# A change to a kernel

A Trainium2 kernel in raw Bass. Each change is traced through the code before it is run; then its result is given, and at the end why.

## The inputs

From the reference program:

~~~python
kernel_name = 'mk_vit_tower_cls_d1_tok_img1024_r4_720e75'
~~~

The reference program's inputs, by name, type and shape:

~~~text
x: float32 [32, 3, 96, 96]
cls_tok: float32 [1, 1, 256]
L0_tok_W: float32 [256, 768]
L0_tok_b: float32 [256]
L0_tok_pos_embd: float32 [1, 36, 256]
L0_attn_Wq: float32 [256, 256]
L0_attn_Wk: float32 [256, 256]
L0_attn_Wv: float32 [256, 256]
L0_attn_Wo: float32 [256, 256]
L0_attn_Wg1: float32 [256, 16]
L0_attn_Wg2: float32 [16, 256]
L0_attn_ln_w: float32 [256]
L0_attn_ln_b: float32 [256]
L0_ffn_gate_weight: float32 [32, 256]
L0_ffn_gate_bias: float32 [32]
L0_ffn_w_gate: float32 [32, 256, 128]
L0_ffn_w_up: float32 [32, 256, 128]
L0_ffn_w_down: float32 [32, 128, 256]
L0_ffn_shared_w_gate: float32 [256, 128]
L0_ffn_shared_w_up: float32 [256, 128]
L0_ffn_shared_w_down: float32 [128, 256]
L0_ffn_anchor_w_gate: float32 [16, 256, 64]
L0_ffn_anchor_w_up: float32 [16, 256, 64]
L0_ffn_anchor_w_down: float32 [16, 64, 256]
~~~

## The kernel

This version passes the check below. Parts that the changes do not touch are left out, as marked.

~~~python
from contextlib import ExitStack
import numpy as np
import concourse.bass as bass
from concourse import mybir
F32 = mybir.dt.float32
I32 = mybir.dt.int32
U32 = mybir.dt.uint32
ALU = mybir.AluOpType
ACT = mybir.ActivationFunctionType
AX = mybir.AxisListType
P = 128
D = 256
KC = D // P
IMAGES, PATCHES = 32, 36
SEQ = PATCHES + 1
TOKENS = IMAGES * SEQ
PC = 3 * 16 * 16 // P
HEADS, HD = 16, 16
TT = 3 * SEQ
TP = 112
TILES = [TT] * (IMAGES // 3) + [IMAGES % 3 * SEQ]
NT = len(TILES)
BLOCKS = [[0, 1], [2, 3], [4, 5], [6, 7], [8, 9], [10]]
# ... lines 24 to 26 left out
FIRST = [tiles[0] * TT for tiles in BLOCKS]
# ... lines 28 to 30 left out
EXPERTS, GROUPS, TOPK = 32, 4, 6
GE = EXPERTS // GROUPS
ANCHORS = 16
LISTS = EXPERTS + ANCHORS
CHOICES = TOPK + 1
RANKED = EXPERTS + 2
TAKEN = 2.0 ** 100
ROUTED_SCALE, ANCHOR_ALPHA = 0.2, 0.1
HIDDEN, ANCHOR_HIDDEN = P, P // 2
UP_COLS, ANCHOR_UP_COLS = KC * 2 * HIDDEN, KC * 2 * ANCHOR_HIDDEN
WX, ANCHOR_WX = UP_COLS + D, ANCHOR_UP_COLS + D
ANCHOR_COLS = ANCHORS * ANCHOR_WX
# ... lines 43 to 58 stand in the diff
def build(nc, pt, wt, posr, brow, wqkv, wo, wg1, wg2, lnwb, gwt, gbias, sgu, sd, wx,
          ident_c, cmask_c, turn_c, parity_c, cs_c, before_c, small_c, out):
    with ExitStack() as ctx:
        def sb(name, shape, dt=F32):
            return ctx.enter_context(nc.sbuf_tensor(name, shape, dt))
        def sem(name):
            return ctx.enter_context(nc.semaphore(name))
        W = sb("W", [P, W_COLS])
# ... lines 67 to 105 left out
        bias_rt = sb("bias_rt", [P, EXPERTS])
        w_sgu = sb("w_sgu", [P, KC, D])
        w_sd = sb("w_sd", [P, D])
        ident = sb("ident", [P, P])
        causal = sb("causal", [TT, TT])
        turn = sb("turn", [P, P])
        parity = sb("parity", [P, 2])
# ... lines 113 to 125 stand in the diff
        e_sb = sb("e_sb", [P, 2 * HEADS * TT])
        energy = e_sb[:, :].rearrange("p (u h t) -> p u h t", u=2, h=HEADS)
        stats = sb("stats", [P, 2, 6])
        mv = sb("mv", [P, 3, 2, 2])
        nwt = sb("nwt", [P, 4, 3, 2])
        nwt_i = nwt[:, :, :, :].bitcast(I32)
        sig = sb("sig", [P, 2, EXPERTS])
# ... lines 133 to 143 left out
        base = sb("base", [P, LISTS])
        warm = sb("warm", [P, 1])
        least = sb("least", [P, 2 * GROUPS])
        fifth = sb("fifth", [P, 2])
        magic = sb("magic", [P, 3, 2])
        rnk = sb("rnk", [P, 2, LISTS])
# ... lines 150 to 164 stand in the diff
            at[0] += n
            assert at[0] <= 2 * HEADS * TT
            return v
        G = later(4 * ROW).rearrange("p (u r) -> p u r", u=4)
        GT = later(2 * D).rearrange("p (u k s) -> p u k s", u=2, k=KC)
        S = later(2 * P).rearrange("p (u s) -> p u s", u=2)
# ... lines 171 to 184 stand in the diff
        emb_ps, h_emb, ln_ok, xn_ok, xnT_ps, xnT_ok = (sem("emb_ps"), sem("h_emb"), sem("ln_ok"), sem("xn_ok"),
                                                        sem("xnT_ps"), sem("xnT_ok"))
        qk_ps, qk_ok, v_ps, v_ok, wg_ps, wg_ok = (sem("qk_ps"), sem("qk_ok"), sem("v_ps"), sem("v_ok"), sem("wg_ps"),
                                                  sem("wg_ok"))
        gate_ps, gate_ok, rot_ps, rope_ok, qh_ok = sem("gate_ps"), sem("gate_ok"), sem("rot_ps"), sem("rope_ok"), sem("qh_ok")
        en_ps, en_ok, av_ps, og_ok, sq_ok = sem("en_ps"), sem("en_ok"), sem("av_ps"), sem("og_ok"), sem("sq_ok")
        wo_ps, h2_ok, x2_ok, x2T_ps, x2T_ok = (sem("wo_ps"), sem("h2_ok"), sem("x2_ok"), sem("x2T_ps"), sem("x2T_ok"))
        rt_ps, rt_ok, ch_ok, ch_done, rank_ps, slot_ok = (sem("rt_ps"), sem("rt_ok"), sem("ch_ok"), sem("ch_done"),
                                                          sem("rank_ps"), sem("slot_ok"))
        su_ps, ss_ok, sh_ok, sd_ps, hs_ok = sem("su_ps"), sem("ss_ok"), sem("sh_ok"), sem("sd_ps"), sem("hs_ok")
        wide_ok, fold_ps, bias_ok, fold_ok = sem("wide_ok"), sem("fold_ps"), sem("bias_ok"), sem("fold_ok")
        dchain = sem("dchain")
        ini, ini_d = sem("ini"), sem("ini_d")
        scat, scat_anchor, empty = sem("scat"), sem("scat_anchor"), sem("empty")
        cols_ok, table_ps, table_ok = sem("cols_ok"), sem("table_ps"), sem("table_ok")
        g_ld = [sem(f"g_ld{u}") for u in range(4)]
# ... lines 201 to 227 stand in the diff
        def patch_view(b):
            lo = PC * FIRST[b]
            return patches[:, lo:lo + PC * SIZES[b]].rearrange("p (c t) -> p c t", c=PC)
        def load_chunk(eng, c):
            n = SIZES[0]
            eng.dma_start(w_patch[:, c, :], wt[:, c, :]).then_inc(chunk[c], 16)
            eng.dma_start(patches[:, c * n:(c + 1) * n], pt[:, c * n:(c + 1) * n]).then_inc(chunk[c], 16)
# ... lines 235 to 243 left out
        def _(sp):
            for c in range(0, PC, 2):
                load_chunk(sp, c)
            for dst, src in ((posb, posr), (brow_sb, brow)):
                sp.dma_start(dst[:, :], src).then_inc(ld["first"], 16)
            for dst, src in ((w_g1, wg1), (w_g2, wg2)):
                sp.dma_start(dst[:, :], src).then_inc(ld["gates"], 16)
            for dst, src in ((ident, ident_c), (small, small_c)):
                sp.dma_start(dst[:, :], src).then_inc(ld["consts"], 16)
            def load_patches(b):
                lo = PC * FIRST[b]
                sp.dma_start(patches[:, lo:lo + PC * SIZES[b]], pt[:, lo:lo + PC * SIZES[b]]).then_inc(ld[f"patch{b}"], 16)
            load_patches(1)
            sp.dma_start(w_qkv[:, :, :], wqkv).then_inc(ld["consts"], 16)
            for dst, src in ((turn, turn_c), (parity, parity_c)):
                sp.dma_start(dst[:, :], src).then_inc(ld["consts"], 16)
            sp.dma_start(cossin[:, :, :], cs_c).then_inc(ld["consts"], 16)
            for dst, src in ((w_o, wo), (ln_wb, lnwb), (w_route, gwt), (w_sgu, sgu)):
                sp.dma_start(dst[:, :, :], src).then_inc(ld["rest"], 16)
            for dst, src in ((causal, cmask_c), (before, before_c), (bias_rt, gbias), (w_sd, sd)):
                sp.dma_start(dst[:, :], src).then_inc(ld["rest"], 16)
            for b in range(2, NB):
                load_patches(b)
# ... lines 267 to 276 stand in the diff
            sp.wait_ge(h2_ok, NT)
            for p in range(LATE_PIECES):
                width = -(-(late[2] - late[1]) // LATE_PIECES)
                lo = late[1] + p * width
                hi = min(lo + width, late[2])
                sp.dma_start(W[:, lo:hi], wx[:, lo:hi]).then_inc(ld["late1"], 16)
# ... lines 283 to 290 stand in the diff
                    sp.wait_ge(meta_ok, i - 3)
                else:
                    sp.wait_ge(av_ps, NT)
                row = entry(mybir.EngineType.SP, 1, i, DUMMY_ROW)
# ... lines 295 to 305 stand in the diff
                sp.dma_start(out_v[:, lo:hi, :], h[0:TP, lo:hi, :]).then_inc(out_st, 16)
            sp.wait_ge(out_st, 16 * len(PIECES[-1]))
# ... lines 308 to 321 stand in the diff
                    pool.indirect_dma_start(rows_d, bass.IndirectOffsetOnAxis(ap=slot[0:n, t, j:j + 1], axis=0),
                                            xrow[0:n, t, :], None).then_inc(done, 16)
            half = CHOICES // 2 + 1
            for b, tiles in enumerate(BLOCKS[:-1]):
                pool.wait_ge(slot_ok, b + 1)
                for t in tiles:
                    scatter(t, [0], scat_anchor)
                for t in tiles:
                    scatter(t, range(1, half if t == NT - 2 else CHOICES), scat)
            pool.wait_ge(slot_ok, NB)
# ... lines 332 to 344 stand in the diff
                t, at = BLOCKS[b][i], i * TT
                if b and lo == 0:
                    pe.wait_ge(ld[f"patch{b}"], 16)
                if i == 0 and b and lo == 0:
# ... lines 349 to 358 left out
            def fold():
                pe.wait_ge(ld["rest"], 16 * 8)
                pe.wait_ge(ini, 5)
# ... lines 362 to 368 left out
            def normed_transposes(b):
# ... lines 370 to 372 left out
                for t in BLOCKS[b]:
                    i, at = within(b, t)
# ... lines 375 to 378 left out
            def project_heads(b):
                n = SIZES[b]
                pe.wait_ge(xnT_ok, b + 1)
                for half in range(2):
                    for c in range(KC):
                        lo = half * D + c * P
# ... lines 385 to 388 left out
            def project_values(b):
                for t in BLOCKS[b]:
                    i, at = within(b, t)
# ... lines 392 to 495 left out
            def shared_up(b):
# ... lines 497 to 501 left out
                elif b < 4:
                    pe.wait_ge(en_ok, 4 * NT)
# ... lines 504 to 510 left out
            def shared_down(b):
# ... lines 512 to 516 left out
                for t in BLOCKS[b]:
                    (i, at), n = within(b, t), TILES[t]
                    m = pe.matmul(down_bank(b)[0:n, i * D:(i + 1) * D], s_hid[:, b % 2, at:at + n], w_sd[:, :],
                                  start=True, stop=True)
# ... lines 521 to 529 stand in the diff
                if j == -1:
                    embed(0, 0)
                    embed(0, 1)
                    gate_weights()
# ... lines 534 to 604 left out
            pe.wait_ge(table_ok, 1)
            pe.wait_ge(hs_ok, NB)
            def turn_rows(i, u):
                pe.wait_ge(g_ld[u % 4], (i - u % 4) * 4 + 16)
# ... lines 609 to 643 stand in the diff
                load_chunk(act, c)
            def widen():
                act.wait_ge(ld["rest"], 16 * 8)
                act.wait_ge(ini, 5)
                for k in range(KC):
                    act.activation(w_ow[:, k, :], w_o[:, k, :], ACT.Copy, scale=ln_wb[:, k, 0:1])
# ... lines 650 to 652 left out
            def fold_bias():
                act.wait_ge(fold_ps, 1)
                act.copy(bias_o[:, :], B[3][:, 0:D]).then_inc(bias_ok, 1)
            def normal(dst, src, t, b, w, done):
                n, i = TILES[t], t - BLOCKS[b][0]
                act.activation(dst, src, ACT.Identity, scale=nwt[0:n, 1, w, i:i + 1], bias=nwt[0:n, 3, w, i:i + 1]).then_inc(done, 1)
# ... lines 659 to 664 left out
            def normed_copy(b):
                act.wait_ge(xnT_ps, b + 1)
                act.copy(xnT[:, :, 0:SIZES[b]], two_chunks(B[1], SIZES[b])).then_inc(xnT_ok, 1)
            def qkv_copies(b):
# ... lines 669 to 673 left out
                for t in BLOCKS[b]:
# ... lines 675 to 677 left out
                    act.copy(v_pad[0:n, i, :, 2 * HD:3 * HD], of_pair[:, :, 1, :]).then_inc(v_ok, 1)
            def gate_tanh(b):
                act.wait_ge(gate_ps, b + 1)
                act.activation(gate_th[:, :, 0:SIZES[b]], two_chunks(B[2], SIZES[b]), ACT.Tanh, scale=0.5).then_inc(gate_ok, 1)
            def split_heads(b):
                act.wait_ge(rope_ok, b + 1)
                for odd in range(2):
                    m = act.activation(q_two[:, odd, :, 0:SIZES[b]], qk[:, 0:KC, 0:SIZES[b]], ACT.Copy,
                                       scale=parity[:, odd:odd + 1])
# ... lines 687 to 694 left out
            def second_copy(b):
                act.wait_ge(x2T_ps, b + 1)
                act.copy(x2T[:, :, FIRST[b]:FIRST[b] + SIZES[b]], two_chunks(B[1], SIZES[b])).then_inc(x2T_ok, 1)
# ... lines 698 to 708 left out
            act.wait_ge(ini, 1)
            act.activation(warm[:, :], ones[:, 0:1], ACT.Silu)
            act.wait_ge(wg_ps, 1)
            act.copy(w_gate[:, :, :].rearrange("p k d -> p (k d)"), B[2][:, 0:KC * D]).then_inc(wg_ok, 1)
            for j in range(0, NB + 1):
                _, ahead, mid, last = stage(j)
# ... lines 715 to 745 left out
            def list_weights(i, anchor):
                size = ANCHOR_WX if anchor else WX
                top = (ANCHOR_COLS if anchor else W_COLS) - size
                return W[:, bass.ds(entry(mybir.EngineType.Activation, 0, i, top), size)]
# ... lines 750 to 782 stand in the diff
            def mark(ins):
                count[0] += 1
                ins.then_inc(dchain, 1)
                return count[0]
            def until(n):
                dve.wait_ge(dchain, n)
            def step(ins):
                until(mark(ins))
# ... lines 791 to 817 left out
            def norms(ahead):
                if ahead is not None:
                    dve.wait_ge(xn_ok, BLOCKS[ahead][-1] + 1)
# ... lines 821 to 823 left out
                dve.scalar_tensor_tensor(nwt[:, 3, 1:3, :], mv[:, 1:3, :, 0], -1.0, nwt[:, 1, 1:3, :],
                                         ALU.mult, ALU.mult).then_inc(ln_ok, 1)
            def choose_eight(b):
# ... lines 827 to 831 left out
                ahead, tie = cmp[0:n, 0, 0:k], cmp[0:n, 1, 0:k]
                dve.wait_ge(rt_ok, b + 1)
                step(dve.tensor_tensor(sct, s, bias_rt[0:n, :].unsqueeze(1).to_broadcast([n, k, EXPERTS]), ALU.add))
                for g in range(GROUPS * k):
                    lo = g % GROUPS * GE
# ... lines 837 to 859 left out
            def take_experts(b):
                k, n = len(BLOCKS[b]), TT
                dve.scalar_tensor_tensor(chosen[0:n, 0:k, 0:EXPERTS], swept[0:n, 0:k, 0:EXPERTS], TAKEN,
                                         ones[0:n, 0:k * EXPERTS].rearrange("p (k e) -> p k e", k=k), ALU.is_equal, ALU.mult)
                return mark(dve.tensor_tensor(ai[0:n, 0:k], ti[0:n, 0:k, 2], unit[0:n, 0:k], ALU.logical_shift_right))
            def anchor_number(b):
                k, n = len(BLOCKS[b]), TT
                return mark(dve.tensor_copy(group_of[0:n, 0:k], ai[0:n, 0:k]))
# ... lines 868 to 874 stand in the diff
                dve.wait_ge(ch_ok, b + 1)
                return mark(dve.tensor_tensor(xrow[0:n, t0:t0 + k, D:D + EXPERTS], chosen[0:n, 0:k, 0:EXPERTS],
                                              sig[0:n, 0:k, :], ALU.mult))
            def weight_sums(b):
                t0, k, n = BLOCKS[b][0], len(BLOCKS[b]), TT
                return mark(dve.reduce_sum(wsum[0:n, 0, 0:k], xrow[0:n, t0:t0 + k, D:D + EXPERTS], axis=AX.X))
# ... lines 881 to 886 left out
            def weights(b):
                t0, k, n = BLOCKS[b][0], len(BLOCKS[b]), TT
                w = xrow[0:n, t0:t0 + k, D:D + EXPERTS]
                dve.tensor_tensor(w, w, wsum[0:n, 1, 0:k].unsqueeze(2).to_broadcast([n, k, EXPERTS]),
                                  ALU.mult).then_inc(ch_done, 1)
# ... lines 892 to 946 left out
            def place(b):
# ... lines 948 to 957 left out
                dve.scalar_tensor_tensor(slot[0:TT, t0:t0 + k, :], top_slots[0:TT, 0:k, :], -1.0,
                                         ones[0:TT, 0:8 * k].rearrange("p (k e) -> p k e", k=k),
                                         ALU.add, ALU.mult).then_inc(slot_ok, 1)
                dve.wait_ge(slot_ok, b + 1)
            def embedded(b):
                dve.wait_ge(emb_ps, b + 1)
                t0, k, n = BLOCKS[b][0], len(BLOCKS[b]), TILES[BLOCKS[b][0]]
                dve.tensor_tensor(h[0:n, t0:t0 + k, :], B[0][0:n, 0:k * D].rearrange("p (k d) -> p k d", k=k),
                                  posb[0:n, :].unsqueeze(1).to_broadcast([n, k, D]), ALU.add).then_inc(h_emb, 1)
# ... lines 967 to 975 left out
            def rope(b):
# ... lines 977 to 988 left out
                dve.tensor_tensor(qk[:, :, 0:n], qk[:, :, 0:n], rp[:, :, 0:n], ALU.add).then_inc(rope_ok, 1)
                dve.wait_ge(rope_ok, b + 1)
            def mask_energy(b, t):
                i, n = t - BLOCKS[b][0], TILES[t]
                for r in range(STRIPS):
                    dve.wait_ge(en_ps, 4 * t + r + 1)
                    dve.tensor_tensor(energy[0:n, i, 4 * r:4 * r + 4, 0:n],
                                      B[4 + r][0:n, 0:4 * n].rearrange("p (h t) -> p h t", h=4),
                                      causal[0:n, 0:n].unsqueeze(1).to_broadcast([n, 4, n]),
                                      ALU.mult).then_inc(en_ok, 1)
            def apply_gate(b):
# ... lines 1000 to 1002 left out
                dve.scalar_tensor_tensor(og[:, :, 0:n], gate_th[:, :, 0:n], 1.0,
                                         B[2][:, 0:KC * BT].rearrange("p (c t) -> p c t", c=KC)[:, :, 0:n],
                                         ALU.add, ALU.mult).then_inc(og_ok, 1)
# ... lines 1006 to 1018 left out
            def add_attention(b):
                for t in BLOCKS[b]:
                    i, n = t - BLOCKS[b][0], TILES[t]
                    dve.scalar_tensor_tensor(h[0:n, t, :], B[3 + 4 * i][0:n, 0:D], nwt[0:n, 1, 0, i:i + 1], h[0:n, t, :],
                                             ALU.mult, ALU.add).then_inc(h2_ok, 1)
# ... lines 1024 to 1031 left out
            def shared_mult(b):
# ... lines 1033 to 1036 left out
                dve.tensor_tensor(s_hid[:, b % 2, 0:n], s_gate[:, b % 2, 0:n], up_bank(b)[:, BT:BT + n],
                                  ALU.mult).then_inc(sh_ok, 1)
            def shared_add(b):
# ... lines 1040 to 1042 left out
                dve.tensor_tensor(rows, down_bank(b)[0:n, 0:k * D].rearrange("p (k d) -> p k d", k=k), rows, ALU.add).then_inc(hs_ok, 1)
# ... lines 1044 to 1060 left out
            dve.wait_ge(ini, 5)
            step(dve.tensor_tensor(posb[:, :], posb[:, :], brow_sb[:, :], ALU.add))
            for j in range(-1, NB + 1):
                coming, ahead, mid, last = stage(j)
# ... lines 1065 to 1100 left out
                if 0 < j < NB:
                    norms(ahead)
                if ahead is not None and j > 0:
                    add_bias(ahead)
            shared_mult(2)
# ... lines 1106 to 1174 stand in the diff
                    m = dve.tensor_tensor(h[0:TP, lo:hi, :], h[0:TP, lo:hi, :], sums[:, c, lo:hi, :], ALU.add)
                    if c == CH - 1:
                        m.then_inc(fin_ok, 1)
                if c < CH - 1:
                    step(m)
def host_layout(a):
# ... lines 1181 to 1190 left out
    def lists(gate, up, down):
        n, _, hidden = gate.shape
# ... lines 1193 to 1208 left out
def constants():
    tok = np.arange(TT)
    img, pos = tok // SEQ, tok % SEQ
    causal = ((img[:, None] == img[None]) & (pos[None] >= pos[:, None])).astype(np.float32)
    inv = (1.0 / np.float32(10000.0) ** (np.arange(0, HD, 2, dtype=np.float32) / np.float32(HD))).astype(np.float32)
    ang = np.arange(SEQ).astype(np.float32)[:, None] * inv[None]
    cos, sin = np.cos(ang).T, np.sin(ang).T
    cs = np.stack([np.concatenate([cos, cos], 0), np.concatenate([-sin, sin], 0)], 1)
    cs = np.tile(cs, (P // HD, 1, 1))
    row = np.arange(P)
# ... lines 1219 to 1231 stand in the diff
    import concourse.bacc as bacc
    from concourse.bass_utils import run_bass_kernel_spmd
    nc = bacc.Bacc("TRN2", target_bir_lowering=False, num_devices=1)
    arrays, args = {}, {}
    for name, a in {**host_layout(inputs), **constants()}.items():
# ... lines 1237 to 1243 stand in the diff
    return rows[:TOKENS].reshape(IMAGES, SEQ, D)
~~~

## The check

Each version is built for the chip and then run in the instruction-level simulator with its race detector on. The run must end, and the outputs must be finite and agree with the reference within bounds. A version can fail by a data race, a semaphore race, a deadlock, NaN or inf, wrong values, a read of memory that it has not written, or a refusal by the build. The simulator fills memory that was never written with NaN and refuses most reads of bytes that still belong to an earlier tile.

## Change 1, to the kernel above

~~~diff
--- before.py
+++ after.py
@@ -43,16 +43,37 @@
 W_COLS = EXPERTS * WX + ANCHOR_COLS
 LIST_ROWS = TOKENS
 DUMMY_ROW = LISTS * LIST_ROWS
-ROW = D + LISTS + 1
+ALPHA_COL, TOKEN_COL = D + EXPERTS, D + EXPERTS + 1
+ROW = TOKEN_COL + 1
 ROUTED_TILES = (TOKENS * TOPK + EXPERTS * (P - 1)) // P
-ANCHOR_TILES = (TOKENS + ANCHORS * (P - 1)) // P
+ANCHOR_PACKED = -(-TOKENS // P)
+ANCHOR_TILES = ANCHOR_PACKED + ANCHORS - 1
 XT = ROUTED_TILES + ANCHOR_TILES
 CH = 4
-FILL_ROW = NT * TP
-SUM_ROWS = 11 * P
+RING = D + 1
+SUM_ROWS = NT * TP
+SPARE_ROW = SUM_ROWS + 16
+SUMS = SPARE_ROW + 2 * 96
+LEAD, BODY, TURNS = 16, 12, 7
+FIRST_ROUTED = 9
+def is_anchor(i):
+    return 0 <= i < FIRST_ROUTED or (LEAD <= i < XT and (i - LEAD) % BODY in (2, 8))
+def anchors_before(i):
+    return sum(is_anchor(k) for k in range(i))
+def routed_before(i):
+    return i - anchors_before(i)
+def adds_before(i):
+    return sum(not is_anchor(k) for k in range(i % CH, i, CH))
+def in_turn(fn, u, j):
+    return fn(u) if j is None else j * (fn(u + BODY) - fn(u)) + (2 * fn(u) - fn(u + BODY))
 EARLY_COLS = 19482
+TRI4 = 3 * LISTS
+SMALL = TRI4 + 20
 PIECES = [[(0, NT)], [(0, NT)], [(0, 6), (6, NT)], [(0, 4), (4, 7), (7, 9), (9, 10), (10, NT)]]
-assert FILL_ROW + P <= SUM_ROWS
+LAST_CHAINS = [1, 2, 3, 0]
+assert SUMS % 96 == 0 and SUMS >= SPARE_ROW + P
+assert sum(is_anchor(i) for i in range(XT)) == ANCHOR_TILES
+assert not any(is_anchor(i) for i in range(FIRST_ROUTED, LEAD + 2)) and is_anchor(FIRST_ROUTED - 1)
 LATE_PIECES = 10
 BIG = 3.0e38
 assert CH == 4 == len(PIECES) and XT % CH == 0
@@ -113,13 +134,15 @@
         cossin = sb("cossin", [P, 2, SEQ])
         before = sb("before", [P, P])
         ones = sb("ones", [P, P])
-        small = sb("small", [P, 3 * LISTS + 16 + 2])
-        iota_l, base0, tri4, pcol = (small[:, 0:LISTS], small[:, LISTS:2 * LISTS],
-                                     small[:, 2 * LISTS:2 * LISTS + 16], small[:, 2 * LISTS + 16:2 * LISTS + 17])
-        w_start = small[:, 2 * LISTS + 17:3 * LISTS + 17]
+        small = sb("small", [P, SMALL])
+        of_lists = small[:, 0:3 * LISTS].rearrange("p (q l) -> p q l", q=3)
+        iota_a, base0, tri4 = small[:, LISTS:LISTS + ANCHORS], small[:, 2 * LISTS:3 * LISTS], small[:, TRI4:TRI4 + 16]
+        pcol, number, of_anchor, spare_row = (small[:, TRI4 + 16 + q:TRI4 + 17 + q] for q in range(4))
+        ring = sb("ring", [P, ANCHOR_PACKED * RING])
         h = sb("h", [P, NT, D])
         xrow = sb("xrow", [P, NT, ROW])
-        xrow_i = xrow[:, :, :].bitcast(I32)
+        token_row = sb("token_row", [P, NT + 1], I32)
+        spare = sb("spare", [P, 2, ANCHOR_PACKED])
         x2T = sb("x2T", [P, KC, TOKENS])
         s_gate = sb("s_gate", [P, 2, BT])
         s_hid = sb("s_hid", [P, 2, BT])
@@ -150,15 +173,12 @@
         claimed = sb("claimed", [P, 2, LISTS])
         top_slots = sb("top_slots", [P, 2, 8])
         slot = sb("slot", [P, NT, 8], I32)
-        dups = sb("dups", [P, P])
         wsum = sb("wsum", [P, 2, 2])
-        cnt_i = sb("cnt_i", [P, LISTS], I32)
-        tabf = sb("tabf", [P, 6, LISTS])
-        tcol = sb("tcol", [P, 8])
-        table = sb("table", [1, 3, P], I32)
-        fresh = sb("fresh", [P, P])
+        cnt_i = sb("cnt_i", [P, 2, LISTS], I32)
+        tcol = sb("tcol", [P, 16])
+        table = sb("table", [1, 4, P], I32)
+        valid = turn
         padrow = sb("padrow", [P, ROW])
-        padrow_i = padrow[:, :].bitcast(I32)
         at = [0]
         def later(n):
             v = e_sb[:, at[0]:at[0] + n]
@@ -171,14 +191,16 @@
         H = later(2 * P).rearrange("p (u s) -> p u s", u=2)
         UPW = sb("UPW", [P, 2, UP_COLS])
         Y = later(4 * D).rearrange("p (u s) -> p u s", u=4)
-        G_i = G.bitcast(I32)
+        tabf = e_sb[:, 0:18 * LISTS].rearrange("p (q l) -> p q l", q=18)
+        edges = later(2 * P).rearrange("p (u s) -> p u s", u=2)
         wcol = sb("wcol", [P, XT])
         tok_of = sb("tok_of", [P, XT], I32)
         tok = sb("tok", [P, CH], I32)
+        tok_anchor = sb("tok_anchor", [P, ANCHOR_PACKED], I32)
         sums = W[0:TP, 0:CH * NT * D].rearrange("p (c t d) -> p c t d", c=CH, t=NT)
         B = [ctx.enter_context(nc.psum_tensor(f"B{i}", [P, 512], F32)) for i in range(8)]
         rows_d = nc.dram_tensor("rows_d", [DUMMY_ROW + P, ROW], F32).ap()
-        sums_d = [nc.dram_tensor(f"sums{c}_d", [SUM_ROWS, D], F32).ap() for c in range(CH)]
+        sums_d = [nc.dram_tensor(f"sums{c}_d", [SUMS, D], F32).ap() for c in range(CH)]
         ld = {n: sem(f"ld_{n}") for n in ["first", "gates", "consts", "rest", "lists", "late0", "late1"] +
               [f"patch{b}" for b in range(1, NB)]}
         chunk = [sem(f"chunk{c}") for c in range(PC)]
@@ -201,27 +223,18 @@
         T_ps, gt_ok, U_ps, silu_ok, H_ok, upw_ok, D_ps, Y_ok = (
             sem("T_ps"), sem("gt_ok"), sem("U_ps"), sem("silu_ok"), sem("H_ok"), sem("upw_ok"), sem("D_ps"), sem("Y_ok"))
         added = [sem(f"added{c}") for c in range(CH)]
-        meta_ok = sem("meta_ok")
+        meta_ok, acc_ok, tok_ok, ring_ok, ids_ok = sem("meta_ok"), sem("acc_ok"), sem("tok_ok"), sem("ring_ok"), sem("ids_ok")
         fin_ld = [[sem(f"fin_ld{c}_{q}") for q in range(len(PIECES[c]))] for c in range(CH)]
         fin_ok, out_st = sem("fin_ok"), sem("out_st")
         block = ctx.enter_context(nc.Block())
-        def is_anchor(i, anchor):
-            return i < ANCHOR_TILES if isinstance(i, int) else anchor
         def groups(eng, body):
-            def straight(lo, hi):
-                for i in range(lo, hi):
-                    body(i, i, i < ANCHOR_TILES)
-            def loop(lo, hi, anchor):
-                with eng.Fori(lo // 4, hi // 4) as j:
-                    for u in range(4):
-                        body(4 * j + u, u + 4, anchor)
-            last_anchor = (ANCHOR_TILES - 2) // 4 * 4
-            first_routed = -(-(ANCHOR_TILES + 1) // 4) * 4
-            straight(0, 4)
-            loop(4, last_anchor, True)
-            straight(last_anchor, first_routed)
-            loop(first_routed, XT - 4, False)
-            straight(XT - 4, XT)
+            for i in range(LEAD):
+                body(i, i, None)
+            with eng.Fori(1, TURNS + 1) as j:
+                for q in range(BODY):
+                    body(BODY * j + (LEAD - BODY + q), LEAD + q, j)
+            for i in range(LEAD + BODY * TURNS, XT):
+                body(i, i, None)
         def entry(engine, q, i, top):
             return nc.values_load(table[0:1, q, bass.ds(i, 1)], engines=(engine,), min_val=0, max_val=top,
                                   skip_runtime_bounds_check_because="the table is computed within these bounds")
@@ -267,10 +280,13 @@
             sp.wait_ge(ini, 5)
             sp.dma_start(rows_d[0:DUMMY_ROW, :].rearrange("(l r) n -> r l n", r=LIST_ROWS)[0:P, :, :],
                          padrow[:, :].unsqueeze(1).to_broadcast([P, LISTS, ROW])).then_inc(empty, 16)
+            lo = EXPERTS * LIST_ROWS - P
+            sp.dma_start(rows_d[lo:lo + ANCHORS * LIST_ROWS, :].rearrange("(l r) n -> r l n", r=LIST_ROWS)[0:P, :, :],
+                         padrow[:, :].unsqueeze(1).to_broadcast([P, ANCHORS, ROW])).then_inc(empty, 16)
             sp.dma_start(W[:, 0:late[0]], wx[:, 0:late[0]]).then_inc(ld["lists"], 16)
             for c in range(CH):
-                sp.dma_start(sums_d[c].rearrange("(a p) n -> p a n", p=P),
-                             padrow[:, 0:D].unsqueeze(1).to_broadcast([P, SUM_ROWS // P, D])).then_inc(ini_d, 16)
+                sp.dma_start(sums_d[c].rearrange("(p a) n -> p a n", p=96),
+                             padrow[0:96, 0:D].unsqueeze(1).to_broadcast([96, SUMS // 96, D])).then_inc(ini_d, 16)
             sp.dma_start(rows_d[DUMMY_ROW:DUMMY_ROW + P, :], padrow[:, :]).then_inc(ini_d, 16)
             sp.wait_ge(h_emb, NB)
             sp.dma_start(W[:, late[0]:late[1]], wx[:, late[0]:late[1]]).then_inc(ld["late0"], 16)
@@ -283,8 +299,8 @@
             sp.wait_ge(scat_anchor, 16 * NT)
             sp.wait_ge(ini_d, 16 * (CH + 1))
             sp.wait_ge(table_ok, 1)
-            def load_rows(i, u, anchor):
-                if isinstance(i, int) and i == ANCHOR_TILES:
+            def load_rows(i, u, j):
+                if isinstance(i, int) and i == FIRST_ROUTED:
                     sp.wait_ge(scat, 16 * NT * TOPK)
                 if not isinstance(i, int) or i >= 4:
                     sp.wait_ge(T_ps, i - 3)
@@ -295,11 +311,11 @@
                 sp.dma_start(G[:, u % 4, :], rows_d[bass.ds(row, P), :]).then_inc(g_ld[u % 4], 16)
             groups(sp, load_rows)
             sp.wait_ge(D_ps, XT)
-            for c in range(CH):
-                sp.wait_ge(added[c], 16 * (XT // CH))
-                by_partition = sums_d[c][0:FILL_ROW, :].rearrange("(p t) n -> p t n", t=NT)
-                for q, (lo, hi) in enumerate(PIECES[c]):
-                    sp.dma_start(sums[:, c, lo:hi, :], by_partition[:, lo:hi, :]).then_inc(fin_ld[c][q], 16)
+            for k, c in enumerate(LAST_CHAINS):
+                sp.wait_ge(added[c], 16 * (adds_before(XT + c) + (ANCHOR_PACKED if k == CH - 1 else 0)))
+                by_partition = sums_d[c][1:SUM_ROWS + 1, :].rearrange("(p t) n -> p t n", t=NT)
+                for q, (lo, hi) in enumerate(PIECES[k]):
+                    sp.dma_start(sums[:, k, lo:hi, :], by_partition[:, lo:hi, :]).then_inc(fin_ld[k][q], 16)
             out_v = out.rearrange("(p t) n -> p t n", t=NT)
             for q, (lo, hi) in enumerate(PIECES[-1]):
                 sp.wait_ge(fin_ok, q + 1)
@@ -308,14 +324,18 @@
         @block.gpsimd
         def _(pool):
             pool.memset(ones[:, :], 1.0).then_inc(ini, 1)
-            pool.memset(padrow[:, 0:ROW - 1], 0.0)
-            pool.iota(padrow_i[:, ROW - 1:ROW], pattern=[[0, 1]], base=FILL_ROW, channel_multiplier=1).then_inc(ini, 1)
-            pool.memset(xrow[:, :, D + EXPERTS:D + LISTS], ANCHOR_ALPHA)
-            pool.iota(xrow_i[:, :, ROW - 1], pattern=[[1, NT]], base=0, channel_multiplier=NT).then_inc(ini, 1)
+            pool.memset(padrow[:, 0:TOKEN_COL], 0.0)
+            pool.memset(xrow[:, :, ALPHA_COL:TOKEN_COL], ANCHOR_ALPHA)
+            pool.iota(token_row[:, 0:NT], pattern=[[1, NT]], base=1, channel_multiplier=NT)
+            pool.iota(token_row[:, NT:NT + 1], pattern=[[0, 1]], base=SPARE_ROW, channel_multiplier=1).then_inc(ids_ok, 1)
+            pool.wait_ge(ids_ok, 1)
+            pool.tensor_copy(padrow[:, TOKEN_COL:ROW], token_row[:, NT:NT + 1]).then_inc(ini, 1)
+            pool.tensor_copy(xrow[:, :, TOKEN_COL], token_row[:, 0:NT]).then_inc(ini, 1)
             pool.memset(h[:, :, :], 0.0).then_inc(ini, 1)
             pool.memset(v_pad[:, :, :, :], 0.0).then_inc(ini, 1)
+            pool.memset(ring[:, :], 0.0).then_inc(ring_ok, 1)
             pool.wait_ge(ini, 5)
-            pool.wait_ge(empty, 16)
+            pool.wait_ge(empty, 32)
             def scatter(t, choices, done):
                 n = TILES[t]
                 for j in choices:
@@ -332,13 +352,22 @@
             scatter(NT - 1, [0], scat_anchor)
             for t in (NT - 2, NT - 1):
                 scatter(t, range(half if t == NT - 2 else 1, CHOICES), scat)
-            def add_rows(i, u, anchor):
+            def add_rows(i, u, j):
+                if is_anchor(u):
+                    return
                 c = u % CH
-                pool.wait_ge(Y_ok, i + 1)
+                pool.wait_ge(Y_ok, in_turn(routed_before, u, j) + 1)
                 pool.nop(nofuse=True)
                 pool.indirect_dma_start(sums_d[c], bass.IndirectOffsetOnAxis(ap=tok[:, c:c + 1], axis=0),
                                         Y[:, c, :], None, compute_op=ALU.add).then_inc(added[c], 16)
             groups(pool, add_rows)
+            c = LAST_CHAINS[-1]
+            pool.wait_ge(acc_ok, ANCHOR_TILES)
+            pool.wait_ge(tok_ok, 1)
+            pool.wait_ge(added[c], 16 * adds_before(XT + c))
+            for t in range(ANCHOR_PACKED):
+                pool.indirect_dma_start(sums_d[c], bass.IndirectOffsetOnAxis(ap=tok_anchor[:, t:t + 1], axis=0),
+                                        ring[:, t * RING:t * RING + D], None, compute_op=ALU.add).then_inc(added[c], 16)
         @block.tensor
         def _(pe):
             def embed(b, i, lo=0, hi=PC):
@@ -521,9 +550,10 @@
                 m.then_inc(sd_ps, 1)
             def table_rows():
                 pe.wait_ge(cols_ok, 1)
-                for q in range(3):
-                    pe.matmul(B[6][0:1, q * P:(q + 1) * P], tcol[:, q:q + 1], ident[:, :], start=True, stop=True)
-                pe.matmul(B[6][:, 3 * P:4 * P], ones[:, :], dups[:, :], start=True, stop=True).then_inc(table_ps, 1)
+                for q, column in enumerate((0, 8, 1, 9)):
+                    pe.matmul(B[6][0:1, q * P:(q + 1) * P], tcol[:, column:column + 1], ident[:, :], start=True, stop=True)
+                pe.matmul(B[1][:, 0:2 * P], ones[:, :], edges[:, :, :].rearrange("p a b -> p (a b)"),
+                          start=True, stop=True).then_inc(table_ps, 1)
             for j in range(-1, NB + 1):
                 coming, ahead, mid, last = stage(j)
                 tiles = BLOCKS[mid] if mid is not None else []
@@ -609,35 +639,37 @@
                 for k in range(KC):
                     m = pe.transpose(B[u % 2][:, k * P:(k + 1) * P], G[:, u % 4, k * P:(k + 1) * P], ident[:, :])
                 m.then_inc(T_ps, 1)
-            def up(i, u, anchor):
+            def up(i, u):
                 pe.wait_ge(gt_ok, i + 1)
                 pe.wait_ge(upw_ok, i + 1)
-                parts = 1 if anchor else 2
+                parts = 1 if is_anchor(u) else 2
                 for m in range(parts):
                     for k in range(KC):
                         at = (k * parts + m) * P
                         mm = pe.matmul(B[2 + u % 2][:, m * P:(m + 1) * P], UPW[:, u % 2, at:at + P], GT[:, u % 2, k, :],
                                        start=k == 0, stop=k == KC - 1)
                 mm.then_inc(U_ps, 1)
-            def down(i, u, anchor):
+            def down(i, u):
+                anchor = is_anchor(u)
                 size, at = (ANCHOR_WX, ANCHOR_UP_COLS) if anchor else (WX, UP_COLS)
                 e = entry(mybir.EngineType.PE, 0, i, (ANCHOR_COLS if anchor else W_COLS) - size)
-                if isinstance(i, int) and i == ANCHOR_TILES:
+                if isinstance(i, int) and i == FIRST_ROUTED:
                     pe.wait_ge(ld["late0"], 16)
                     pe.wait_ge(ld["late1"], 16 * LATE_PIECES)
                 pe.wait_ge(H_ok, i + 1)
-                pe.matmul(B[6 + u % 2][:, 0:D], H[:, u % 2, :], W[:, bass.ds(e, size)][:, at:at + D],
+                n = ANCHOR_HIDDEN if anchor else HIDDEN
+                pe.matmul(B[6 + u % 2][:, 0:D], H[0:n, u % 2, :], W[0:n, bass.ds(e, size)][:, at:at + D],
                           start=True, stop=True).then_inc(D_ps, 1)
-            def list_tile(i, u, anchor):
-                up(i, u, anchor)
+            def list_tile(i, u, j):
+                up(i, u)
                 if not isinstance(i, int) or i + 2 < XT:
                     turn_rows(i + 2, u + 2)
                 if not isinstance(i, int) or i >= 1:
-                    down(i - 1, u - 1, is_anchor(i - 1, anchor))
+                    down(i - 1, u - 1)
             turn_rows(0, 0)
             turn_rows(1, 1)
             groups(pe, list_tile)
-            down(XT - 1, XT - 1, False)
+            down(XT - 1, XT - 1)
         @block.scalar
         def _(act):
             for c in range(1, PC, 2):
@@ -750,33 +782,34 @@
             def copy_up(weights, u, anchor):
                 n = ANCHOR_UP_COLS if anchor else UP_COLS
                 act.copy(UPW[:, u % 2, 0:n], weights[:, 0:n]).then_inc(upw_ok, 1)
-            def hidden_silu(i, u, anchor):
-                n = ANCHOR_HIDDEN if anchor else HIDDEN
-                ahead = not isinstance(i, int) or i + 2 < XT
-                if isinstance(i, int) and i + 2 == ANCHOR_TILES:
+            def hidden_silu(i, u, j):
+                n = ANCHOR_HIDDEN if is_anchor(u) else HIDDEN
+                ahead = j is not None or i + 2 < XT
+                if j is None and i + 2 == FIRST_ROUTED:
                     act.wait_ge(ld["late0"], 16)
                     act.wait_ge(ld["late1"], 16 * LATE_PIECES)
                 if ahead:
-                    weights = list_weights(i + 2, is_anchor(i + 2, anchor))
+                    weights = list_weights(i + 2, is_anchor(u + 2))
                 act.wait_ge(U_ps, i + 1)
                 act.activation(S[0:n, u % 2, :], B[2 + u % 2][0:n, 0:P], ACT.Silu).then_inc(silu_ok, 1)
                 if ahead:
-                    copy_up(weights, u + 2, is_anchor(i + 2, anchor))
-                if not isinstance(i, int) or i >= 1:
-                    weigh(i - 1, u - 1)
-            def weigh(i, u):
+                    copy_up(weights, u + 2, is_anchor(u + 2))
+                if u > 0 and not is_anchor(u - 1):
+                    weigh(i - 1, u - 1, j)
+            def weigh(i, u, j):
+                c = u % CH
                 act.wait_ge(D_ps, i + 1)
                 act.wait_ge(meta_ok, i + 1)
-                if not isinstance(i, int) or i >= CH:
-                    act.wait_ge(added[u % 4], (i - u % 4) * (16 // CH))
-                act.copy(tok[:, u % 4:u % 4 + 1], tok_of[:, bass.ds(i, 1)])
-                act.activation(Y[:, u % 4, :], B[6 + u % 2][:, 0:D], ACT.Copy, scale=wcol[:, bass.ds(i, 1)]).then_inc(Y_ok, 1)
+                if adds_before(u) > 0:
+                    act.wait_ge(added[c], 16 * in_turn(adds_before, u, j))
+                act.copy(tok[:, c:c + 1], tok_of[:, bass.ds(i, 1)])
+                act.activation(Y[:, c, :], B[6 + u % 2][:, 0:D], ACT.Copy, scale=wcol[:, bass.ds(i, 1)]).then_inc(Y_ok, 1)
             act.wait_ge(ld["lists"], 16)
             act.wait_ge(table_ok, 1)
             copy_up(list_weights(0, True), 0, True)
             copy_up(list_weights(1, True), 1, True)
             groups(act, hidden_silu)
-            weigh(XT - 1, XT - 1)
+            weigh(XT - 1, XT - 1, None)
         @block.vector
         def _(dve):
             count = [0]
@@ -868,7 +901,7 @@
             def take_anchors(b):
                 k, n = len(BLOCKS[b]), TT
                 dve.tensor_tensor(chosen[0:n, 0:k, EXPERTS:LISTS], group_of[0:n, 0:k].unsqueeze(2).to_broadcast([n, k, ANCHORS]),
-                                  iota_l[0:n, 0:ANCHORS].unsqueeze(1).to_broadcast([n, k, ANCHORS]),
+                                  iota_a[0:n, :].unsqueeze(1).to_broadcast([n, k, ANCHORS]),
                                   ALU.is_equal).then_inc(ch_ok, 1)
             def raw_weights(b):
                 t0, k, n = BLOCKS[b][0], len(BLOCKS[b]), TT
@@ -1106,69 +1139,119 @@
             choose(NB - 1)
             shared_add(2)
             place(NB - 1)
-            counts, tiles_of, ends, starts, mine, t5 = (tabf[:, q, :] for q in range(6))
-            list_c, row_c, weight_c, start_c, over_c, base_c, used_c, dup_c = (tcol[:, q:q + 1] for q in range(8))
+            E = EXPERTS
+            lead, row_start, counts, behind = (tabf[:, q, :] for q in range(4))
+            row_end, starts, ends, mine, t5, many, new = (tabf[:, q, :] for q in range(4, 11))
+            picked = tabf[:, 11:18, :]
+            list_c, weight_c, base_c, lead_c, start_c, count_c, behind_c, used_c, row_c, place_c, lo_c, hi_c, t_c, shift_c, \
+                from_c, to_c = (tcol[:, q:q + 1] for q in range(16))
             step(dve.scalar_tensor_tensor(counts, base[:, :], -1.0, base0, ALU.add, ALU.subtract))
-            step(dve.tensor_scalar(cnt_i[:, :], counts, float(P - 1), None, ALU.add))
-            step(dve.tensor_scalar(cnt_i[:, :], cnt_i[:, :], 7, None, ALU.logical_shift_right))
-            step(dve.tensor_copy(tiles_of, cnt_i[:, :]))
-            dve.tensor_tensor_scan(ends[:, 0:EXPERTS], ones[:, 0:EXPERTS], tiles_of[:, 0:EXPERTS],
-                                   float(ANCHOR_TILES), ALU.mult, ALU.add)
-            step(dve.tensor_tensor_scan(ends[:, EXPERTS:LISTS], ones[:, 0:ANCHORS], tiles_of[:, EXPERTS:LISTS],
-                                        0.0, ALU.mult, ALU.add))
-            step(dve.tensor_tensor(starts, ends, tiles_of, ALU.subtract))
+            step(dve.tensor_scalar(cnt_i[:, 0, :], counts, float(P - 1), None, ALU.add))
+            step(dve.tensor_scalar(cnt_i[:, 0, :], cnt_i[:, 0, :], 7, 7, ALU.logical_shift_right, ALU.logical_shift_left))
+            dve.tensor_copy(mine[:, 0:E], cnt_i[:, 0, 0:E])
+            step(dve.tensor_copy(mine[:, E:LISTS], counts[:, E:LISTS]))
+            dve.tensor_tensor_scan(row_end[:, 0:E], ones[:, 0:E], mine[:, 0:E], 0.0, ALU.mult, ALU.add)
+            step(dve.tensor_tensor_scan(row_end[:, E:LISTS], ones[:, E:LISTS], mine[:, E:LISTS], 0.0, ALU.mult, ALU.add))
+            dve.tensor_scalar(cnt_i[:, 0, :], row_end, float(P - 1), None, ALU.add)
+            step(dve.tensor_tensor(row_start, row_end, mine, ALU.subtract))
+            step(dve.tensor_copy(cnt_i[:, 1, :], row_start))
+            step(dve.tensor_scalar(cnt_i[:, :, :], cnt_i[:, :, :], 7, None, ALU.logical_shift_right))
+            dve.memset(new[:, 0:1], 0.0)
+            dve.tensor_copy(ends, cnt_i[:, 0, :])
+            step(dve.tensor_copy(lead, cnt_i[:, 1, :]))
+            dve.tensor_tensor(new[:, 1:LISTS], lead[:, 1:LISTS], lead[:, 0:LISTS - 1], ALU.is_equal)
+            dve.scalar_tensor_tensor(behind, lead, -float(P), row_start, ALU.mult, ALU.add)
+            step(dve.tensor_tensor(t5, ends, lead, ALU.subtract))
+            step(dve.scalar_tensor_tensor(many, counts, 0.0, t5, ALU.is_gt, ALU.mult))
+            dve.tensor_tensor_scan(ends[:, 0:E], ones[:, 0:E], many[:, 0:E], float(ANCHOR_TILES), ALU.mult, ALU.add)
+            dve.tensor_tensor_scan(ends[:, E:LISTS], ones[:, E:LISTS], many[:, E:LISTS], 0.0, ALU.mult, ALU.add)
+            step(dve.scalar_tensor_tensor(t5, new, -1.0, behind, ALU.add, ALU.mult))
+            step(dve.tensor_tensor(starts, ends, many, ALU.subtract))
+            dve.tensor_tensor_scan(behind[:, 0:E], new[:, 0:E], t5[:, 0:E], 0.0, ALU.mult, ALU.add)
+            step(dve.tensor_tensor_scan(behind[:, E:LISTS], new[:, E:LISTS], t5[:, E:LISTS], 0.0, ALU.mult, ALU.add))
             shared_mult(3)
-            dve.tensor_scalar(mine, starts, pcol, None, ALU.is_le)
-            step(dve.tensor_scalar(t5, ends, pcol, None, ALU.is_gt))
-            step(dve.tensor_tensor(mine, mine, t5, ALU.mult))
-            step(dve.tensor_scalar(counts, counts, -float(P), 0.0, ALU.add, ALU.max))
+            dve.tensor_tensor(lead, lead, starts, ALU.subtract)
+            step(dve.tensor_scalar(t5, ends, number, None, ALU.is_gt))
+            step(dve.scalar_tensor_tensor(mine, starts, number, t5, ALU.is_le, ALU.mult))
             dve.reduce_sum(used_c, mine, axis=AX.X)
-            for col, of_list in ((start_c, starts), (over_c, counts), (base_c, base0), (weight_c, iota_l), (list_c, w_start)):
-                step(dve.tensor_tensor(t5, mine, of_list, ALU.mult))
-                step(dve.reduce_sum(col, t5, axis=AX.X))
-            step(dve.tensor_tensor(dup_c, pcol, start_c, ALU.subtract))
-            step(dve.tensor_scalar(dup_c, dup_c, float(P), None, ALU.mult))
-            step(dve.tensor_tensor(row_c, dup_c, over_c, ALU.min))
-            step(dve.tensor_tensor(dup_c, dup_c, row_c, ALU.subtract))
-            step(dve.tensor_tensor(row_c, row_c, base_c, ALU.add))
-            step(dve.tensor_scalar(used_c, used_c, -float(DUMMY_ROW), float(DUMMY_ROW), ALU.mult, ALU.add))
-            dve.tensor_tensor(row_c, row_c, used_c, ALU.add)
-            dve.tensor_scalar(dups[:, :], ident[:, :], dup_c, None, ALU.mult)
+            dve.tensor_tensor(picked[:, 0:3, :], of_lists, mine.unsqueeze(1).to_broadcast([P, 3, LISTS]), ALU.mult)
+            step(dve.tensor_tensor(picked[:, 3:7, :], tabf[:, 0:4, :], mine.unsqueeze(1).to_broadcast([P, 4, LISTS]), ALU.mult))
+            step(dve.reduce_sum(tcol[:, 0:7], picked, axis=AX.X))
+            step(dve.scalar_tensor_tensor(t_c, lead_c, number, used_c, ALU.add, ALU.mult))
+            dve.scalar_tensor_tensor(place_c, t_c, float(RING), of_anchor, ALU.mult, ALU.mult)
+            step(dve.scalar_tensor_tensor(lo_c, t_c, -float(P), start_c, ALU.mult, ALU.add))
+            dve.tensor_scalar(from_c, lo_c, 0.0, None, ALU.is_lt)
+            step(dve.tensor_scalar(hi_c, lo_c, count_c, float(P), ALU.add, ALU.min))
+            step(dve.scalar_tensor_tensor(t_c, hi_c, -1.0, behind_c, ALU.mult, ALU.subtract))
+            step(dve.scalar_tensor_tensor(t_c, t_c, float(P), from_c, ALU.add, ALU.mult))
+            dve.tensor_scalar(used_c, used_c, -float(DUMMY_ROW), float(DUMMY_ROW), ALU.mult, ALU.add)
+            step(dve.tensor_tensor(shift_c, t_c, behind_c, ALU.add))
+            dve.scalar_tensor_tensor(from_c, lo_c, 0.0, shift_c, ALU.max, ALU.add)
+            dve.tensor_tensor(base_c, base_c, used_c, ALU.add)
+            dve.tensor_tensor(t_c, lo_c, shift_c, ALU.add)
+            step(dve.tensor_tensor(to_c, hi_c, shift_c, ALU.add))
+            dve.tensor_scalar(edges[:, 0, :], ident[:, :], from_c, None, ALU.mult)
+            dve.tensor_scalar(edges[:, 1, :], ident[:, :], to_c, None, ALU.mult)
+            dve.tensor_tensor(row_c, base_c, t_c, ALU.subtract)
             dve.tensor_scalar(weight_c, weight_c, float(D), None, ALU.add).then_inc(cols_ok, 1)
             shared_mult(4)
             shared_add(3)
             dve.wait_ge(table_ps, 1)
-            dve.tensor_copy(table[:, :, :].rearrange("p a b -> p (a b)"), B[6][0:1, 0:3 * P])
-            dve.tensor_scalar(fresh[:, :], B[6][:, 3 * P:4 * P], pcol, None, ALU.is_le).then_inc(table_ok, 1)
+            dve.tensor_copy(table[:, :, :].rearrange("p a b -> p (a b)"), B[6][0:1, 0:4 * P]).then_inc(table_ok, 1)
+            step(dve.tensor_scalar(edges[:, :, :].rearrange("p a b -> p (a b)"), B[1][:, 0:2 * P], pcol, None, ALU.is_gt))
+            step(dve.tensor_tensor(valid[:, :], edges[:, 1, :], edges[:, 0, :], ALU.subtract))
             dve.wait_ge(table_ok, 1)
             shared_mult(5)
             shared_add(4)
             shared_add(5)
+            def place_of(i):
+                return entry(mybir.EngineType.DVE, 3, i, (ANCHOR_PACKED - 1) * RING)
             def take_rows(i, v):
-                dyn = not isinstance(i, int)
+                at = entry(mybir.EngineType.DVE, 2, i, ALPHA_COL)
+                mask = valid[:, bass.ds(i, 1)]
+                if is_anchor(v):
+                    token = ring[:, bass.ds(place_of(i) + D, 1)]
                 dve.wait_ge(T_ps, i + 1)
-                if dyn or i >= 2:
+                if not isinstance(i, int) or i >= 2:
                     dve.wait_ge(U_ps, i - 1)
                 dve.tensor_copy(GT[:, v % 2, :, :].rearrange("p k s -> p (k s)"), B[v % 2][:, 0:D]).then_inc(gt_ok, 1)
-                at = entry(mybir.EngineType.DVE, 2, i, ROW - 1)
-                dve.tensor_tensor(wcol[:, bass.ds(i, 1)], G[:, v % 4, bass.ds(at, 1)], fresh[:, bass.ds(i, 1)], ALU.mult)
-                dve.tensor_copy(tok_of[:, bass.ds(i, 1)], G_i[:, v % 4, ROW - 1:ROW]).then_inc(meta_ok, 1)
-            def hidden(i, u, anchor):
+                dve.tensor_tensor(wcol[:, bass.ds(i, 1)], G[:, v % 4, bass.ds(at, 1)], mask, ALU.mult)
+                if is_anchor(v):
+                    if not isinstance(i, int) or i >= 1:
+                        dve.wait_ge(meta_ok, i)
+                    dve.scalar_tensor_tensor(token, G[:, v % 4, TOKEN_COL:ROW], mask, token, ALU.mult, ALU.add).then_inc(meta_ok, 1)
+                else:
+                    dve.tensor_copy(tok_of[:, bass.ds(i, 1)], G[:, v % 4, TOKEN_COL:ROW]).then_inc(meta_ok, 1)
+            def accumulate(i, v, j):
+                total = ring[:, bass.ds(place_of(i), D)]
+                dve.wait_ge(D_ps, i + 1)
+                dve.wait_ge(meta_ok, i + 1)
+                if anchors_before(v) > 0:
+                    dve.wait_ge(acc_ok, in_turn(anchors_before, v, j))
+                dve.scalar_tensor_tensor(total, B[6 + v % 2][:, 0:D], wcol[:, bass.ds(i, 1)], total,
+                                         ALU.mult, ALU.add).then_inc(acc_ok, 1)
+            def hidden(i, u, j):
                 dve.wait_ge(silu_ok, i + 1)
-                if anchor:
-                    if isinstance(i, int) and i < 2:
-                        dve.memset(H[ANCHOR_HIDDEN:P, u % 2, :], 0.0)
+                if is_anchor(u):
                     n = ANCHOR_HIDDEN
                     ups = B[2 + u % 2][n:2 * n, 0:P]
                 else:
                     n = HIDDEN
                     ups = B[2 + u % 2][:, P:2 * P]
                 dve.tensor_tensor(H[0:n, u % 2, :], S[0:n, u % 2, :], ups, ALU.mult).then_inc(H_ok, 1)
-                if not isinstance(i, int) or i + 2 < XT:
+                if is_anchor(u - 1):
+                    accumulate(i - 1, u - 1, j)
+                if j is not None or i + 2 < XT:
                     take_rows(i + 2, u + 2)
+            dve.wait_ge(ring_ok, 1)
             take_rows(0, 0)
             take_rows(1, 1)
             groups(dve, hidden)
+            dve.wait_ge(meta_ok, XT)
+            tokens = ring[:, :].rearrange("p (t r) -> p t r", r=RING)[:, :, D]
+            step(dve.tensor_scalar(spare[:, 0, :], tokens, 0.0, spare_row, ALU.is_equal, ALU.mult))
+            step(dve.tensor_tensor(spare[:, 1, :], spare[:, 0, :], tokens, ALU.add))
+            dve.tensor_copy(tok_anchor[:, :], spare[:, 1, :]).then_inc(tok_ok, 1)
             for c in range(CH):
                 for q, (lo, hi) in enumerate(PIECES[c]):
                     dve.wait_ge(fin_ld[c][q], 16)
@@ -1219,13 +1302,15 @@
     turn = (row[:, None] == (row[None] ^ (HD // 2))).astype(np.float32)
     parity = (row[:, None] // HD % 2 == np.arange(2)[None]).astype(np.float32)
     before = np.triu(np.ones((P, P), np.float32), 1)
-    small = np.zeros((P, 3 * LISTS + 16 + 2), np.float32)
-    small[:, 0:LISTS] = np.arange(LISTS)
-    small[:, LISTS:2 * LISTS] = np.arange(LISTS) * LIST_ROWS
-    small[:, 2 * LISTS:2 * LISTS + 16] = np.tril(np.ones((GROUPS, GROUPS)), -1).ravel()
-    small[:, 2 * LISTS + 16] = np.arange(P)
-    small[:, 2 * LISTS + 17:3 * LISTS + 17] = [ANCHOR_COLS + e * WX if e < EXPERTS else (e - EXPERTS) * ANCHOR_WX
-                                               for e in range(LISTS)]
+    small = np.zeros((P, SMALL), np.float32)
+    small[:, 0:LISTS] = [ANCHOR_COLS + e * WX if e < EXPERTS else (e - EXPERTS) * ANCHOR_WX for e in range(LISTS)]
+    small[:, LISTS:2 * LISTS] = np.minimum(np.arange(LISTS), EXPERTS)
+    small[:, 2 * LISTS:3 * LISTS] = np.arange(LISTS) * LIST_ROWS
+    small[:, TRI4:TRI4 + 16] = np.tril(np.ones((GROUPS, GROUPS)), -1).ravel()
+    small[:, TRI4 + 16] = row
+    small[:, TRI4 + 17] = [anchors_before(i) if is_anchor(i) else ANCHOR_TILES + routed_before(i) for i in row]
+    small[:, TRI4 + 18] = [is_anchor(i) for i in row]
+    small[:, TRI4 + 19] = SPARE_ROW + row
     return dict(ident_c=np.eye(P, dtype=np.float32), cmask_c=causal, turn_c=turn, parity_c=parity, cs_c=cs.astype(np.float32),
                 before_c=before, small_c=small)
 def kernel(**inputs):
@@ -1237,7 +1322,7 @@
         a = np.ascontiguousarray(a)
         arrays[f"in_{name}"] = a
         args[name] = nc.dram_tensor(f"in_{name}", a.shape, mybir.dt.from_np(a.dtype), kind="ExternalInput").ap()
-    out = nc.dram_tensor("out_h", (FILL_ROW, D), F32, kind="ExternalOutput").ap()
+    out = nc.dram_tensor("out_h", (SUM_ROWS, D), F32, kind="ExternalOutput").ap()
     build(nc, **args, out=out)
     r = run_bass_kernel_spmd(nc, [arrays], core_ids=[0])
     rows = r.results[0]["out_h"].reshape(TP, NT, D)[:TT].transpose(1, 0, 2).reshape(NT * TT, D)
~~~

### Trace

1. The hunks in order.
- Constants: ROW, tile kinds, chain counts, SUMS, PIECES order.
- SBUF: `small` relaid; `ring`, `token_row`, `spare` and `tok_anchor` added; `valid = turn`; `tabf` and `edges` laid on `e_sb`; `table` gets 4 rows.
- Semaphores acc_ok, tok_ok, ring_ok, ids_ok; `groups` becomes 16 straight, 7 turns of 12, then straight.
- SP: second `empty` DMA, 96-partition zeroing, FIRST_ROUTED wait, LAST_CHAINS.
- Pool: float token ids, `ring` memset, `add_rows` skips anchors, ten final adds.
- PE: 4 table rows in B[6], edges into B[1], K=64 anchor down.
- ACT: `weigh` only for routed tiles. DVE: new table arithmetic, `accumulate`, `tok_anchor`. Host: `small` contents, output size.

2. Constants. TOKENS=1184, ROUTED_TILES=11168//128=87, ANCHOR_PACKED=10, ANCHOR_TILES=25, XT=112. Anchors are 0..8, then 18, 24, 30, ... at two per 12 over 96 tiles: 9+16=25. SUM_ROWS=1232, SPARE_ROW=1248, SUMS=1440=96*15, at least 1376. The asserts hold. Loop: 16+84=100, tail 100..111.

3. Does `in_turn` give the right counts? At j=1 it equals fn(u), and it adds fn(u+12)-fn(u) per turn. `routed_before` grows by 10 and `anchors_before` by 2. Chain adds: u=16 has k=16,20,(24 anchor), so 2; the next turn 28,32,(36) gives 2. u=15 has 15,19,23, then 27,31,35: 3 and 3. The loop's `u-1`=15 is routed, as is 27. `u+2`=28,29 are routed, matching 100,101. Period 12 keeps u%4 and u%2 equal to i's.

4. Int to float ids. `pool.wait_ge(ids_ok, 1)` stands between the iotas and both `tensor_copy`s, and each core copies its own partitions. `ini` still gets five increments: ones, padrow, xrow, h, v_pad. Ids start at 1, matching `sums_d[c][1:SUM_ROWS + 1]`; fp32 holds them exactly.

5. Table arithmetic, column names. picked is `of_lists` (weight start, min(l,32), base), then tabf 0..3 (lead, row_start, counts, behind), which are tcol 0..6 as named. Names total 16; `(0, 8, 1, 9)` gives list, row, weight, place. tabf uses 11+7=18 rows. Alpha: 32+256=ALPHA_COL, the declared top.

6. Does an anchor tile read unwritten DRAM rows? Take count 100 at offset 60 of ring tile 0, following a list of 60. First piece: lo=60, hi=128. The first list in the tile has behind 0, so shift=0, t=60, row=base-60, and list rows -60..67 are read. Rows before base are padded by the new DMA at `EXPERTS * LIST_ROWS - P`. Second piece: lo=-68, hi=32, shift=96, t=28, row=base-28, so list rows -28..99 are read with valid partitions 96..127. A tail therefore never reads past its count. A list that starts in that tile gets behind=-32, hence partitions 0 upwards and rows under 128, which are padded. Tail and starters are disjoint in the ring tile.

7. Routed lists: k=0 reads rows 0..127. The last tile has hi=count-128k, shift=128-hi, row=base+count-128, with valid from 128-hi. An unused tile gives lo=hi=0, row=DUMMY_ROW, weight column 256 of a zero row, and distinct spare ids. The first nonempty anchor list has t=0, so before `scat` is waited for no anchor load touches expert rows that are being scattered.

8. DVE read after write. row_end is stepped before its readers; `ends`/`lead` are followed by a step; the ends scans precede the t5 step that `starts` relies on; behind reads stepped `new` and t5; `lead - starts` is followed by two steps before picked. Then t_c, lo, hi, t_c, t_c, shift and to are each stepped before use. `row_c` reads base_c and t_c, both issued before the stepped to_c. used_c is covered likewise. No dependent pair without a wait was found.

9. `tabf` lies on G (0..863 of 1160). SP loads G only after `table_ok`, which follows cols_ok and table_ps, so tabf is finished. `later` totals 1160+512+256+256+1024+256=3464, within 3552. `turn` serves rope only in the printed code, and DVE itself consumed those results.

10. B[1] is read by DVE after table_ok has risen. Could PE's `turn_rows(1, 1)` write it meanwhile? PE also has `pe.wait_ge(hs_ok, NB)`, and the sixth hs_ok comes from `shared_add(5)`, after the stepped read. Whether a late shared bank is B[1] stands in lines left out.

11. Ring updates. Token writes at one place: `dve.wait_ge(meta_ok, i)` orders them. Sums: `acc_ok` waits for every earlier accumulate; i=18 waits for 9, i=24 for 10, i=30 (j=2,u=18) for 11. The 25th is i=108, in hidden(109). The memset is covered by `ring_ok`. One PSUM input with SBUF scalar and addend is legal. Top index is 2313+256=2569 of 2570.

12. PSUM reuse. accumulate(i) precedes hidden(i+2)'s H_ok on DVE, and down(i+2) waits for that. For routed tiles weigh(i) precedes silu(i+2), which the same H_ok needs. accumulate(i-1) waits for D_ps, whose down(i-1) needs H_ok(i), already given, and turn_rows(i+2), whose load needs only meta_ok(i-1). No cycle is found.

13. K=64 down reads H[0:64] and W[0:64], so the removed memset is not needed.

14. Chains. weigh waits for `added[c]` before overwriting tok/Y: i=9 has none before it, i=15 waits for 16. Pool waits for `routed_before`+1. The final adds wait for all of chain 0, acc_ok 25 and tok_ok.

15. Do the ten unordered accumulates collide? The Trainium skill's DMA page warns that overlapping accumulates lose additions. Ring tiles 0..8 hold 128 distinct tokens each; tile 9 holds 32 plus 96 spare rows, one per partition. Destinations are disjoint. SP waits for 16*(adds+10) on that chain, and fin_ld[k] matches the DVE order.

16. Space. ring adds 10,280 bytes, table 512; dups, fresh, tabf, xrow and padrow give back near 2.9 KB. Visible buffers come to roughly 210,000 bytes of the about 208 KiB that the skill's SBUF page leaves, but lines 67 to 105 and 133 to 143 are left out, so the total cannot be formed.

17. Weighing: no fault was followed to an end. The riskiest new access is the ring's read-modify-write at a register offset, closed by the `acc_ok` and `meta_ok` waits; next is B[1], closed for list tiles by `hs_ok`. The remaining doubts are space and unseen banks. The forecast is a pass.

Verdict before the run: it passes the check (chance of passing: 77 in 100).

### Result

The version passed the check. It also gave the right result on a Trainium2 chip.

## Why change 1 passed

A near version failed with a data race:

~~~text
RaceCondition: Single-core race (core 0)
WRITE(e_sb) without proper synchronization with prior op READ(e_sb) which is PE instruction #712, but this WRITE is only synchronized with PE instructions through #707. The current op is SDMA packets on HWDGE queue of SP (qSPDynamicHW) engines 0,1,2,3,4,5,6,7,8,9,10,11,12,13,14,15 (#64 on engine 0).
Prior Instruction I-2143 :  PE Matmult wait:S[g_ld0]>=64 out=[dt.float32@B0_set:[[512, 128], [1, 128]]] in=[dt.float32@ident_set:[[128, 128], [1, 128]], dt.float32@e_sb_set:[[3552, 128], [1, 128]]] start_tensor_calc=True stop_tensor_calc=True is_transpose=True tile_size=(128, 128) tile_position=(0, 0) 
[cut]
~~~

From that version to this one:

~~~diff
--- before.py
+++ after.py
@@ -233,5 +233,5 @@
             with eng.Fori(1, TURNS + 1) as j:
                 for q in range(BODY):
-                    body(BODY * j + q, LEAD + q, j)
+                    body(BODY * j + (LEAD - BODY + q), LEAD + q, j)
             for i in range(LEAD + BODY * TURNS, XT):
                 body(i, i, None)
~~~

The break that the near version shows is the tile index in the rolled loop. `Fori(1, TURNS + 1)` starts at j=1 after 16 straight tiles. `BODY * j + (LEAD - BODY + q)` gives 12+4+0=16 on the first trip and 84+4+11=99 on the last, so the tail starts at 100.

The near version used `BODY * j + q`, so its seventeenth body ran as i=12 with u=16. `load_rows` loads `G[:, u % 4, :]`, slot 0, after `sp.wait_ge(T_ps, i - 3)`. That wait is for 9, although slot 0 is free only when tile 12's transposes raise `T_ps` to 13. The message fits. The PE read waits for g_ld0>=64, and `(i - u % 4) * 4 + 16` is 64 at i=12. The offending write is an SP DMA into `e_sb`, where `G` lies. That this write is the first rolled load is likely, since the message gives no loop index.

In this version i=16 waits for 13. The rule comes from the code: a load into a four-slot ring must wait for the read four tiles earlier. The message shows the checker enforcing it. The DMA page supports it: DMA engines wait on no semaphore, so only the issuing queue's wait protects the slot.

The trace in hindsight. The forecast was right. Step 3 (period 12 keeps slots and banks aligned) and step 11, whose "i=30 (j=2,u=18)" uses 24+4+2, carry the index. No step ran the first rolled `load_rows` against `T_ps`. Step 12 touches that load's wait, but its "needs only meta_ok(i-1)" is false as written: `load_rows` for tile i+2 also waits for `T_ps` to reach i-1. The finding of no cycle stands, because those transposes are earlier on PE.
Step 9 is false in "`turn` serves rope only in the printed code". The printed code shows its load and `valid = turn`, and no use in `rope`, whose body is left out. That reuse therefore rested on unseen lines.
Steps 10 and 16 also left doubts on omitted lines: the late shared banks and the space total. The build, the simulator pass and the right chip result settle space; the race detector reported nothing on the banks or on `turn`. Other recounts hold: 25 anchor tiles, 3464 of 3552, place top 2313.

To carry over. When a rolled loop follows unrolled tiles, compute the global index at the first and last trip, and check that each ring-slot wait covers the slot's previous use, which for `G` is the tile exactly one ring length earlier.
